# A change to a kernel

A Trainium2 kernel in raw Bass. Each change is traced through the code before it is run; then its result is given, and at the end why.

## The inputs

From the reference program:

~~~python
kernel_name = 'mk_decoder_postln_d1_seqx_r4_51a430'
~~~

The reference program's inputs, by name, type and shape:

~~~text
x: float32 [4, 1024, 256]
ctx_1024: float32 [4, 154, 256]
L0_attn_W_in: float32 [1024, 256]
L0_attn_conv_w: float32 [512, 1, 4]
L0_attn_conv_b: float32 [512]
L0_attn_W_x: float32 [33, 512]
L0_attn_A_log: float32 [512, 16]
L0_attn_D_param: float32 [512]
L0_attn_W_dt: float32 [512, 1]
L0_attn_b_dt: float32 [512]
L0_attn_W_out: float32 [256, 512]
L0_xattn_Wq: float32 [256, 16, 16]
L0_xattn_Wk: float32 [256, 16, 16]
L0_xattn_Wv: float32 [256, 16, 16]
L0_xattn_bq: float32 [16, 16]
L0_xattn_bk: float32 [16, 16]
L0_xattn_bv: float32 [16, 16]
L0_xattn_Wo: float32 [16, 16, 256]
L0_xattn_bo: float32 [256]
L0_ffn_gate_W: float32 [256, 4]
L0_ffn_gate_b: float32 [4]
L0_ffn_W1: float32 [4, 256, 256]
L0_ffn_b1: float32 [4, 256]
L0_ffn_g1: float32 [4, 256]
L0_ffn_be1: float32 [4, 256]
L0_ffn_W2: float32 [4, 256, 256]
L0_ffn_b2: float32 [4, 256]
L0_ffn_g2: float32 [4, 256]
L0_ffn_be2: float32 [4, 256]
~~~

## The kernel

This version passes the check below. Parts that the changes do not touch are left out, as marked.

~~~python
import concourse.bass as bass
from concourse import mybir
from contextlib import ExitStack
import math
import numpy as np
F32 = mybir.dt.float32
BF16 = mybir.dt.bfloat16
ALU = mybir.AluOpType
ACT = mybir.ActivationFunctionType
AX = mybir.AxisListType
P = 128
BATCH, L, DM = 4, 1024, 256
DI, NS, TAPS = 512, 16, 4
CT = DI // P
KT = DM // P
HALF = 512
TT = L // P
# ... lines 18 to 20 left out
NCH = BATCH * CPB
CTT = TC // P
PARTS = 3
BC = 2 * NS
# ... lines 25 to 27 left out
MASKS = 96
PAR_COLS = 98
NL = L // HALF
NH, HD, S = 16, 16, 154
BLK = 32
HG = P // BLK
G = NH // HG
SM = P
SR = S - SM
E = 4
TG = 4
def mamba_block(nc, x, xT, w_in, w_x, w_out, par, ident_sb, ident, sel_bc, sel_p, bc_dram, x1, ahead, s_ahead, ps, early, late, shared,
                w, ctxT):
    with ExitStack() as ctx:
        def sb(name, shape, dt=F32):
            return ctx.enter_context(nc.sbuf_tensor(name, shape, dt))
        def sem(name):
            return ctx.enter_context(nc.semaphore(name))
# ... lines 46 to 71 left out
        gate = sb("gate", [P, 2, CTT, DI])
# ... lines 73 to 93 left out
        mean = sb("mean", [P, CTT])
        var = sb("var", [P, CTT])
        lnv = sb("lnv", [P, CTT])
        rstd = sb("rstd", [P, CTT])
        newt = sb("newt", [P, CTT])
# ... lines 99 to 115 left out
        s_const = sem("s_const")
# ... lines 117 to 148 left out
        s_sum = sem("s_sum")
# ... lines 150 to 153 left out
        s_r = sem("s_r")
        s_st = sem("s_st")
        s_mv = sem("s_mv")
        s_nw = sem("s_nw")
        s_ln = sem("s_ln")
# ... lines 159 to 169 left out
        def at(i, per, more=0):
# ... lines 171 to 193 left out
        def tokens(i, more=0, count=TC):
# ... lines 195 to 549 left out
        def _(act):
# ... lines 551 to 628 left out
            def guess(k):
                act.wait_ge(s_nw, at(k, 6, 1))
                nc.scalar.activation(lnv[:, :], var[:, :], ACT.Ln).then_inc(s_ln, 1)
                act.wait_ge(s_ln, at(k, 2, 1))
                nc.scalar.activation(rstd[:, :], lnv[:, :], ACT.Exp, scale=-0.5).then_inc(s_ln, 1)
# ... lines 634 to 646 left out
            def psum_decay(i, n):
                for h in range(2):
# ... lines 649 to 651 left out
                    for e in range(2):
                        j = 2 * h + e
                        nc.scalar.activation(bank[:, e, 1:], dt_sb[:, i[1] % 2, j, 1:], ACT.Exp,
                                             scale=negA[:, j * NS + n:j * NS + n + 1]).then_inc(s_decay, 1)
# ... lines 656 to 659 left out
            def take_keys(h):
# ... lines 661 to 664 left out
                for e in range(2):
                    g = 2 * h + e
                    nc.scalar.activation(kT[:, g, :], w_ps[:, e * TC:e * TC + S], ACT.Identity,
                                         bias=w["bqk"][:, G + g:G + g + 1]).then_inc(s_kp, 1)
# ... lines 669 to 684 left out
            def take_query(v):
# ... lines 686 to 690 left out
                nc.scalar.activation(qT[:, g, half * HALF:(half + 1) * HALF], ps[:, 7 if v < G + 3 else 4, :], ACT.Identity,
                                     scale=HD ** -0.5, bias=w["bqk"][:, g:g + 1]).then_inc(s_qc, 1)
# ... lines 693 to 734 left out
            for j in range(CT):
                act.wait_ge(s_in, j // 2 + 1)
                nc.scalar.activation(xs[:, 0, j, :], b_ps[j // 2][:, (j % 2) * TC:(j % 2 + 1) * TC], ACT.Silu,
                                     bias=col("conv_b", j)).then_inc(s_xc, 1)
# ... lines 739 to 742 left out
            for j in range(CT):
                nc.scalar.activation(dt_sb[:, 0, j, :], bu_ps[2][:, 0:TC], ACT.Abs,
                                     scale=col("W_dt", j), bias=col("b_dt", j)).then_inc(s_abs, 1)
# ... lines 746 to 769 left out
        def _(pool):
# ... lines 771 to 811 left out
            def newton(k):
                pool.wait_ge(s_ln, at(k, 2, 2))
                nc.gpsimd.tensor_tensor(newt[:, :], rstd[:, :], rstd[:, :], ALU.mult).then_inc(s_nw, 1)
                pool.wait_ge(s_nw, at(k, 6, 2))
                nc.gpsimd.tensor_tensor(newt[:, :], newt[:, :], var[:, :], ALU.mult).then_inc(s_nw, 1)
                pool.wait_ge(s_nw, at(k, 6, 3))
                nc.gpsimd.tensor_scalar(newt[:, :], newt[:, :], -0.5, 1.5, ALU.mult, ALU.add).then_inc(s_nw, 1)
                pool.wait_ge(s_nw, at(k, 6, 4))
                nc.gpsimd.tensor_tensor(rstd[:, :], rstd[:, :], newt[:, :], ALU.mult).then_inc(s_nw, 1)
                pool.wait_ge(s_nw, at(k, 6, 5))
                nc.gpsimd.tensor_tensor(shift_sb[:, :], mean[:, :], rstd[:, :], ALU.mult).then_inc(s_nw, 1)
# ... lines 823 to 1013 left out
def attn_ffn_block(nc, x1, ctxT, ident_sb, w, w1, w2, ps, late, shared, bo, g2, be2, bias_rows, before, out):
    U = G * NL
    NT = TT // TG
    with ExitStack() as ctx:
        def sb(name, shape, dt=F32):
            return ctx.enter_context(nc.sbuf_tensor(name, shape, dt))
        def sem(name):
            return ctx.enter_context(nc.semaphore(name))
        wq_sb, wk_sb, wv_sb, wo_sb = (w[n] for n in ("wq", "wk", "wv", "wo"))
        bqk_sb, bv_sb, gw_sb, gb_sb = (w[n] for n in ("bqk", "bv", "gw", "gb"))
        lnp_sb = w["lnp"]
        w1_sb = sb("w1_sb", [P, KT, E * DM])
# ... lines 1026 to 1030 left out
        xa = sb("xa", [P, TT, DM])
        stage, x1T, kT, kTr, v_sb, v_rem, ctx_sb, qT, neg, oT, xt = (late[n] for n in ("stage", "x1T", "kT", "kTr", "v", "v_rem",
                                                                                     "ctx", "qT", "neg", "oT", "xt"))
        xT = x1T
        big = sb("big", [P, 2, TG, E * DM])
# ... lines 1036 to 1042 left out
        stats = sb("stats2", [P, TG * E, 6])
        mean = sb("mean2", [P, TG * E])
        var = sb("var2", [P, TG * E])
        lnv = sb("lnv2", [P, TG * E])
        rstd = sb("rstd2", [P, TG * E])
        newt = sb("newt2", [P, TG * E])
# ... lines 1049 to 1063 left out
        acc = sb("acc", [P, TT, DM])
# ... lines 1065 to 1068 left out
        s_const = sem("a_const")
        s_pre = sem("a_pre")
        s_x = sem("a_x")
        s_yt = sem("a_yt")
        s_ytc = sem("a_ytc")
# ... lines 1074 to 1081 left out
        s_r = sem("a_r")
        s_st = sem("a_st")
        s_mv = sem("a_mv")
        s_nw = sem("a_nw")
        s_ln = sem("a_ln")
        s_x2 = sem("a_x2")
# ... lines 1088 to 1093 left out
        s_l1 = sem("a_l1")
        s_l1c = sem("a_l1c")
# ... lines 1096 to 1099 left out
        s_l2c = sem("a_l2c")
        s_n2 = sem("a_n2")
        s_shift = sem("a_shift")
        s_tail = sem("a_tail")
        s_scale = sem("a_scale")
        s_gm = sem("a_gm")
        s_acc = sem("a_acc")
        s_sum = sem("a_sum")
        s_fst = sem("a_fst")
        s_fmv = sem("a_fmv")
        s_fnw = sem("a_fnw")
# ... lines 1111 to 1121 stand in the diff
        RB = TT * G // 2
# ... lines 1123 to 1130 stand in the diff
            for b in range(BATCH):
                turn(b, b + 1 < BATCH, b > 0)
# ... lines 1133 to 1139 stand in the diff
        def _(sp):
            def load_x1(b, dst, ready):
                sp.dma_start(dst, x1[bass.ds(b * L, L), :].rearrange("(t p) n -> p t n", p=P)).then_inc(ready, 16)
            def load_ctx(b):
                sp.dma_start(ctx_sb[:, :, :], ctxT[:, bass.ds(b * S, S)].rearrange("(k p) n -> p k n", p=P)).then_inc(s_ctx, 16)
            load_x1(0, xa[:, :, :], s_x)
            sp.dma_start(bo_sb[:, :], bo.partition_broadcast(P)).then_inc(s_bo, 16)
            sp.dma_start(g2_sb[:, :], g2.partition_broadcast(P)).then_inc(s_const, 16)
            sp.dma_start(be2_sb[:, :], be2.partition_broadcast(P)).then_inc(s_const, 16)
            sp.dma_start(biases[:, :, :].rearrange("p a n -> p (a n)"), bias_rows.partition_broadcast(P)).then_inc(s_const, 16)
            sp.dma_start(before_sb[:, :], before.partition_broadcast(P)).then_inc(s_const, 16)
            sp.dma_start(w1_sb[:, :, :], w1).then_inc(s_const, 16)
            sp.dma_start(w2_sb[:, :, :], w2).then_inc(s_const, 16)
            def store(b):
                sp.wait_ge(s_fin, b * TT + TT)
                sp.dma_start(out[bass.ds(b * L, L), :].rearrange("(t p) n -> p t n", p=P), acc[:, :, :]).then_inc(s_out, 16)
            def turn(b, more, tail):
                if more:
                    sp.wait_ge(s_xt, b * TRB + TRB)
# ... lines 1159 to 1161 left out
                    sp.wait_ge(s_r, b * TT + TT)
                    load_x1(b + 1, xa[:, :, :], s_x)
                if tail:
                    store(b - 1)
            turns(sp, turn)
            def store_half(b, half):
                rows, tiles = bass.ds(b * L + half * HALF, HALF), slice(half * TG, (half + 1) * TG)
                sp.dma_start(out[rows, :].rearrange("(t p) n -> p t n", p=P), acc[:, tiles, :]).then_inc(s_out, 16)
            sp.wait_ge(s_fin, (BATCH - 1) * TT + TG)
            store_half(BATCH - 1, 1)
            sp.wait_ge(s_fact, TG)
            store_half(BATCH - 1, 0)
# ... lines 1174 to 1181 stand in the diff
                                                src[:, half * TG + i, k * P:(k + 1) * P], ident_sb[:, :],
                                                start=i == 0, stop=True, is_transpose=True, skip_group_check=True)
                    last.then_inc(done, 1)
            def keys_values(b, bank):
                pe.wait_ge(s_ctx, b * 16 + 16)
                for g in range(G):
                    for k in range(KT):
                        last = nc.tensor.matmul(ps[:, bank + g // 2, (g % 2) * 256:(g % 2) * 256 + S],
# ... lines 1190 to 1245 left out
            def turn(b, more, tail):
                def scores(u):
# ... lines 1248 to 1256 left out
                    if u == 0:
                        pe.wait_ge(s_qm, 2 * b * NL + 2 * NL)
                        if tail:
                            pe.wait_ge(s_l2c, b * TT - 1)
                        pair(0).then_inc(s_s2, 1)
                        rest()
                        if tail:
                            pe.wait_ge(s_l2c, b * TT)
# ... lines 1265 to 1270 left out
                def values(u):
                    g = u // NL
# ... lines 1273 to 1275 left out
                    nc.tensor.matmul(ps[:, 5 + u % 2, :], v_rem[:, g, :], pT_rem[:, u % 2, :],
                                     start=True, stop=False, skip_group_check=True)
                    for j in range(HG):
                        last = nc.tensor.matmul(ps[BLK * j:BLK * (j + 1), 5 + u % 2, :], v_sb[:, HG * g + j, :],
                                                pT[:, HG * (u % 2) + j, :], start=False, stop=True,
                                                skip_group_check=True)
# ... lines 1282 to 1288 stand in the diff
                for u in range(U + 1):
                    if u < U:
                        scores(u)
# ... lines 1292 to 1295 left out
                    project(t, [0])
                pe.wait_ge(s_o, b * U // 2 + 3)
                for t in range(TG):
# ... lines 1299 to 1305 stand in the diff
                    context(b + 1)
                    pe.wait_ge(s_r, b * TT + TT)
                    keys_values(b + 1, 0)
# ... lines 1309 to 1314 left out
                def gate():
                    for k in range(KT):
                        for j in range(P // BLK):
                            last = nc.tensor.matmul(ps[BLK * j:BLK * (j + 1), 7, HALF - TT * BLK:HALF], gw_sb[:, k, :],
# ... lines 1319 to 1340 stand in the diff
                for what in work:
                    one_round(b + 1, what)
                if more:
                    pe.wait_ge(s_qm, 2 * (b + 1) * NL + 2 * NL - 1)
                for n in range(NT):
                    pe.wait_ge(s_n1, b * TT + TG * (n + 1))
                    def turn_tiles(c):
                        m = n * E * KT + c
                        if more and m == 2:
                            pe.wait_ge(s_qm, 2 * (b + 1) * NL + 2 * NL)
                        if m >= 3:
                            pe.wait_ge(s_hc, b * NT * E * KT + m - 2)
                        for i in range(TG):
                            last = nc.tensor.transpose(ps[:, 4 + m % 3, i * P:(i + 1) * P],
                                                       big[:, n, i, c * P:(c + 1) * P], ident_sb[:, :])
                        last.then_inc(s_h, 1)
                    for c in range(2 * KT):
                        turn_tiles(c)
                    for i in range(TG):
# ... lines 1360 to 1366 stand in the diff
                                last = nc.tensor.matmul(dst, hT[:, e * KT + k, i * P:(i + 1) * P],
                                                        w2_sb[:, e * KT + k, :], start=False, stop=k == KT - 1,
                                                        skip_group_check=True)
                            if i == 0 and e + 2 < E:
                                for k in range(KT):
# ... lines 1372 to 1395 stand in the diff
                                         ACT.Copy).then_inc(done, 1)
            def query(b, u):
                half, g = u // G, u % G
                act.wait_ge(s_q, b * U + u + 1)
                nc.scalar.activation(qT[:, g, half * HALF:(half + 1) * HALF], ps[:, 4 + g, :], ACT.Identity,
                                     scale=HD ** -0.5, bias=bqk_sb[:, g:g + 1]).then_inc(s_qc, 1)
            def final_guess(b):
                act.wait_ge(s_fnw, 5 * b + 1)
                nc.scalar.activation(flnv[:, :], fvar[:, :], ACT.Ln).then_inc(s_fln, 1)
# ... lines 1405 to 1415 stand in the diff
            def weigh_tile(b, n, i, pairs):
                if i == 0 and 0 in pairs:
                    act.wait_ge(s_shift, b * NT + (n + 1))
                for e in pairs:
                    c = i * E + e
                    tile = big[:, n, i, e * DM:(e + 1) * DM]
                    last = nc.scalar.activation(tile, tile, ACT.Identity, scale=scale2[:, n, c:c + 1],
                                                 bias=shift2[:, n, c:c + 1])
                if E - 1 in pairs:
                    last.then_inc(s_n2, 1)
            def turn(b, more, tail):
                def exps(u):
                    if u >= 2:
                        act.wait_ge(s_pv, b * U + u - 1)
                    for i in range(2):
                        act.wait_ge(s_s2, b * 3 * U + 3 * u + i + 1)
                        nc.scalar.activation(pT[:, HG * (u % 2) + 2 * i:HG * (u % 2) + 2 * i + 2, :],
                                             ps[:, 2 * i:2 * i + 2, :], ACT.Exp).then_inc(s_exp, 1)
# ... lines 1434 to 1446 stand in the diff
                for u in range(U):
                    exps(u)
                    if tail:
                        if u == 1:
                            guess(b, -1)
# ... lines 1452 to 1454 left out
                if more:
                    copy_transposed(b + 1, x1T, 4, s_xt, s_xtc)
# ... lines 1457 to 1484 stand in the diff
                        act.wait_ge(s_h, b * NT * E * KT + m + 1)
                        if n:
                            act.wait_ge(s_l2, b * TT + TG * n)
                        nc.scalar.activation(hT[:, c, :], ps[:, 4 + m % 3, :], ACT.Relu, scale=lnp_sb[:, c:c + 1],
                                             bias=lnp_sb[:, E * KT + c:E * KT + c + 1]).then_inc(s_hc, 1)
                        if n and c == E * KT // 2 - 1:
                            evict(TG * n - 1)
# ... lines 1492 to 1500 stand in the diff
                            gate_exp(b)
                    for i in range(TG):
                        t = n * TG + i
                        if t == 0 or i == TG - 1 and n + 1 < NT:
                            continue
# ... lines 1506 to 1518 stand in the diff
                    act.wait_ge(s_fsh, 1)
                    for t in range(TG):
                        nc.scalar.activation(acc[:, t, :], sum_bank(t), ACT.Identity, scale=frstd[:, t:t + 1],
                                             bias=fshift[:, t:t + 1]).then_inc(s_fact, 1)
# ... lines 1523 to 1525 left out
        def _(pool):
            def residual(b):
                pool.wait_ge(s_x, b * 16 + 16)
                nc.gpsimd.tensor_tensor(xa[:, :, :], xa[:, :, :], bo_sb[:, :].unsqueeze(1).to_broadcast([P, TT, DM]),
                                        ALU.add).then_inc(s_xb, 1)
            pool.wait_ge(s_bo, 16)
            residual(0)
            pool.wait_ge(s_const, LOADS * 16)
            def turn(b, more, tail):
# ... lines 1535 to 1545 stand in the diff
                    pool.wait_ge(s_gm, b * TT + t + 1)
                    pool.wait_ge(s_acc, b * ACB + ACB)
                    for e in range(E):
                        nc.gpsimd.tensor_tensor(acc[:, t, :], acc[:, t, :], tile[:, e * DM:(e + 1) * DM],
                                                ALU.add).then_inc(s_sum, 1)
                        pool.wait_ge(s_sum, b * TT * E + E * t + e + 1)
# ... lines 1552 to 1561 stand in the diff
                dve.wait_ge(s_mv, at + 2)
                nc.vector.tensor_tensor(w, w, w, ALU.mult).then_inc(s_mv, 1)
                dve.wait_ge(s_mv, at + 3)
                nc.vector.tensor_scalar(v, v, 1.0 / DM, LN_EPS, ALU.mult, ALU.add).then_inc(s_mv, 1)
                nc.vector.tensor_scalar(m, m, 0.5, None, ALU.mult).then_inc(s_mv, 1)
# ... lines 1567 to 1575 stand in the diff
                nc.vector.tensor_tensor(w, w, v, ALU.mult).then_inc(s_nw, 1)
                dve.wait_ge(s_nw, at + 3)
                nc.vector.tensor_scalar(w, w, -0.5, 1.5, ALU.mult, ALU.add).then_inc(s_nw, 1)
                dve.wait_ge(s_nw, at + 4)
                nc.vector.tensor_tensor(r, r, w, ALU.mult).then_inc(s_nw, 1)
                dve.wait_ge(s_nw, at + 5)
            def final_aggregate(b):
                at = 6 * b
                m, v, w, st = fmean[:, :], fvar[:, :], fnewt[:, :], fstats[:, :, :]
                dve.wait_ge(s_fst, (b + 1) * TT)
                nc.vector.tensor_tensor(m, st[:, :, 1], st[:, :, 4], ALU.add).then_inc(s_fmv, 1)
                nc.vector.tensor_tensor(w, st[:, :, 1], st[:, :, 4], ALU.subtract).then_inc(s_fmv, 1)
                nc.vector.tensor_tensor(v, st[:, :, 2], st[:, :, 5], ALU.add).then_inc(s_fmv, 1)
# ... lines 1589 to 1591 left out
                nc.vector.tensor_scalar(v, v, 1.0 / DM, LN_EPS, ALU.mult, ALU.add).then_inc(s_fmv, 1)
                nc.vector.tensor_scalar(m, m, 0.5, None, ALU.mult).then_inc(s_fmv, 1)
                dve.wait_ge(s_fmv, at + 5)
                nc.vector.scalar_tensor_tensor(out=v, in0=w, scalar=0.25, in1=v, op0=ALU.mult,
                                               op1=ALU.add).then_inc(s_fnw, 1)
            def final_newton(b):
                at = 5 * b
                v, r, w = fvar[:, :], frstd[:, :], fnewt[:, :]
                dve.wait_ge(s_fln, 2 * b + 2)
                nc.vector.tensor_tensor(w, r, r, ALU.mult).then_inc(s_fnw, 1)
                dve.wait_ge(s_fnw, at + 2)
                nc.vector.tensor_tensor(w, w, v, ALU.mult).then_inc(s_fnw, 1)
                dve.wait_ge(s_fnw, at + 3)
                nc.vector.tensor_scalar(w, w, -0.5, 1.5, ALU.mult, ALU.add).then_inc(s_fnw, 1)
                dve.wait_ge(s_fnw, at + 4)
                nc.vector.tensor_tensor(r, r, w, ALU.mult).then_inc(s_fnw, 1)
                dve.wait_ge(s_fnw, at + 5)
            def keys_values(b, bank):
# ... lines 1610 to 1620 left out
                for j in range(HG):
                    rows = slice(BLK * j, BLK * j + SR)
                    nc.vector.tensor_tensor(
                        v_rem[rows, :, BLK * j:BLK * (j + 1)], ps[rows, bank + 3, 0:P].rearrange("p (g c) -> p g c", c=BLK),
                        bv_sb[rows, :].rearrange("p (g j c) -> p g j c", j=HG, c=BLK)[:, :, j, :],
                        ALU.add).then_inc(s_kvc, 1)
# ... lines 1627 to 1632 left out
            def round_neg(b, half, base):
                dve.wait_ge(s_mt, b * NL + half + 1)
                for g in range(0, G, G // 2):
                    q = qT[:, g:g + G // 2, half * HALF:(half + 1) * HALF]
# ... lines 1637 to 1643 left out
            def measure(b, n, i, ready):
                dve.wait_ge(ready, b * TT + (TG * n + i + 1))
# ... lines 1646 to 1652 stand in the diff
                                        wgt[:, TG * n:TG * (n + 1), :].rearrange("p t e -> p (t e)"),
                                        ALU.mult).then_inc(s_scale, 1)
                dve.wait_ge(s_scale, b * NT + (n + 1))
                nc.vector.scalar_tensor_tensor(out=shift2[:, n, :], in0=mean[:, :], scalar=-1.0, in1=scale2[:, n, :],
                                               op0=ALU.mult, op1=ALU.mult).then_inc(s_shift, 1)
            def normalise(n, i):
                for e in range(E):
                    c = i * E + e
                    tile = big[:, n, i, e * DM:(e + 1) * DM]
                    last = nc.vector.tensor_scalar(tile, tile, mean[:, c:c + 1], rstd[:, c:c + 1],
                                                   ALU.subtract, ALU.mult)
                last.then_inc(s_n1, 1)
            def final_stats(b, t):
                dve.wait_ge(s_sum, b * TT * E + E * (t + 1))
                nc.vector.bn_stats(fstats[:, t, :], acc[:, t, :]).then_inc(s_fst, 1)
            def final(b):
                for t in range(TT):
                    nc.vector.tensor_scalar(acc[:, t, :], acc[:, t, :], fmean[:, t:t + 1], frstd[:, t:t + 1],
                                            ALU.subtract, ALU.mult).then_inc(s_fin, 1)
            def gate_scores(b):
                dve.wait_ge(s_gate, b + 1)
                nc.vector.transpose(raw_sc[:, :, :].rearrange("p t i -> p (t i)"), ps[:, 7, HALF - TT * BLK:HALF]).then_inc(s_gt, 1)
                dve.wait_ge(s_gt, b + 1)
                nc.vector.tensor_tensor(sc[:, :, :], raw_sc[:, :, 0:E],
                                        gb_sb[:, :].unsqueeze(1).to_broadcast([P, TT, E]), ALU.add).then_inc(s_gd, 1)
            def gate_ranks(b):
                gd = b * GDB
                dve.wait_ge(s_gd, gd + 1)
                own = sc[:, :, :].unsqueeze(3).to_broadcast([P, TT, E, E])
                other = sc[:, :, :].unsqueeze(2).to_broadcast([P, TT, E, E])
                nc.vector.tensor_reduce(smax[:, :], sc[:, :, :], AX.X, ALU.max).then_inc(s_gd, 1)
                nc.vector.tensor_tensor(cmp1[:, :, :, :], other, own, ALU.is_gt).then_inc(s_gd, 1)
                nc.vector.tensor_tensor(cmp2[:, :, :, :], other, own, ALU.is_equal).then_inc(s_gd, 1)
                dve.wait_ge(s_gd, gd + 2)
                nc.vector.tensor_tensor(wgt[:, :, :], sc[:, :, :], smax[:, :].unsqueeze(2).to_broadcast([P, TT, E]),
                                        ALU.subtract).then_inc(s_gd, 1)
                flat1 = cmp1[:, :, :, :].rearrange("p t e f -> p t (e f)")
                flat2 = cmp2[:, :, :, :].rearrange("p t e f -> p t (e f)")
                dve.wait_ge(s_gd, gd + 4)
                nc.vector.tensor_tensor(flat2, flat2, before_sb[:, :].unsqueeze(1).to_broadcast([P, TT, E * E]),
                                        ALU.mult).then_inc(s_gd, 1)
                dve.wait_ge(s_gd, gd + 6)
                nc.vector.tensor_tensor(flat1, flat1, flat2, ALU.add).then_inc(s_gd, 1)
                dve.wait_ge(s_gd, gd + 7)
                nc.vector.tensor_reduce(rank[:, :, :].rearrange("p t e -> p (t e)"),
                                        cmp1[:, :, :, :].rearrange("p t e f -> p (t e) f"), AX.X,
                                        ALU.add).then_inc(s_gd, 1)
            def gate_weights(b):
                gd = b * GDB
                dve.wait_ge(s_ge, b + 1)
                dve.wait_ge(s_gd, gd + 8)
                nc.vector.scalar_tensor_tensor(out=wgt[:, :, :], in0=rank[:, :, :], scalar=1.5, in1=wgt[:, :, :],
                                               op0=ALU.is_lt, op1=ALU.mult).then_inc(s_gd, 1)
                dve.wait_ge(s_gd, gd + 9)
                nc.vector.tensor_reduce(wsum[:, :], wgt[:, :, :], AX.X, ALU.add).then_inc(s_gd, 1)
                dve.wait_ge(s_gd, gd + 10)
                nc.vector.reciprocal(wsum[:, :], wsum[:, :]).then_inc(s_gd, 1)
                dve.wait_ge(s_gd, gd + 11)
                nc.vector.tensor_tensor(wgt[:, :, :], wgt[:, :, :], wsum[:, :].unsqueeze(2).to_broadcast([P, TT, E]),
                                        ALU.mult).then_inc(s_gd, 1)
            def turn(b, more, tail):
                def residual(b):
                    dve.wait_ge(s_out, b * 16 + 16)
                    for t in range(TT):
                        nc.vector.tensor_scalar(acc[:, t, :], xt[:, t, :], 2.0, None, ALU.mult).then_inc(s_acc, 1)
                pieces = [(e, t) for e in range(E) for t in range(TT)]
                def bias(count):
                    dve.wait_ge(s_gd, b * GDB + GDB)
                    for e, t in [pieces.pop(0) for _ in range(count)]:
                        dve.wait_ge(s_acc, b * ACB + TT * e + t + 1)
                        nc.vector.scalar_tensor_tensor(out=acc[:, t, :], in0=be2_sb[:, e * DM:(e + 1) * DM],
                                                       scalar=wgt[:, t, e:e + 1], in1=acc[:, t, :], op0=ALU.mult,
                                                       op1=ALU.add).then_inc(s_acc, 1)
                def attend(u):
# ... lines 1727 to 1738 left out
                    if g % 2:
                        dve.wait_ge(s_div, b * U + u + 1)
                        nc.vector.transpose(oT[:, g // 2, half * HALF:(half + 1) * HALF], packed[:, half, :]).then_inc(s_o, 1)
                for u in range(U):
                    if tail and u == 0:
                        for i in range(TG):
                            measure(b - 1, NT - 1, i, s_l2c)
                        aggregate(b, -1)
                    if tail and u == 1:
                        weigh(b - 1, NT - 1)
                    attend(u)
# ... lines 1750 to 1776 stand in the diff
                    if work and slot >= SKIP:
                        one_round(b + 1, work.pop(0))
                for t in range(TT):
                    advance(2 * t)
                    if t == TT - 1:
                        normalise(0, TG - 1)
# ... lines 1783 to 1808 stand in the diff
                    gate_ranks(b)
                    residual(b)
                    gate_weights(b)
                    bias(TT)
                    for i in range(TG):
                        measure(b, 0, i, s_l2c)
                    aggregate(b, 1 + NT)
                    bias(TT)
# ... lines 1817 to 1830 stand in the diff
                    dve.wait_ge(s_n2, b * TT + t + 1)
                    nc.vector.tensor_tensor(tile, tile, g2_sb[:, :], ALU.mult).then_inc(s_tail, 1)
                def sum_stats(t):
                    dve.wait_ge(s_psum, ORDER.index(t) + 1)
# ... lines 1835 to 1850 stand in the diff
                final_aggregate(b)
                final_newton(b)
                nc.vector.scalar_tensor_tensor(out=fshift[:, :], in0=fmean[:, :], scalar=-1.0, in1=frstd[:, :],
                                               op0=ALU.mult, op1=ALU.mult).then_inc(s_fsh, 1)
                for t in range(TG, TT):
                    nc.vector.tensor_scalar(acc[:, t, :], sum_bank(t), fmean[:, t:t + 1], frstd[:, t:t + 1],
# ... lines 1857 to 1859 left out
            last_tail(BATCH - 1)
def decoder_block(nc, x, xT, w_in, w_x, w_out, par, ident, sel_bc, sel_p, ctxT, wq, wk, wv, wo, bo, bqk, bv,
# ... lines 1862 to 1865 left out
    with ExitStack() as ctx:
        ident_sb = ctx.enter_context(nc.sbuf_tensor("ident_sb", [P, P], F32))
# ... lines 1868 to 1870 left out
        ps = ctx.enter_context(nc.psum_tensor("ps", [P, 8, HALF], F32))
        def area(name, size):
            return ctx.enter_context(nc.sbuf_tensor(name, [P, size], F32))
# ... lines 1874 to 1888 left out
        late = dict(zip(("stage", "x1T", "kT", "kTr", "v", "v_rem"),
                        views(weights, (TT, DM), (KT, L), (G, S), (G, P), (NH, BLK), (G, P))))
        late["ctx"] = ctx.enter_context(nc.sbuf_tensor("ctx_sb", [P, KT, S], F32))
# ... lines 1892 to 1917 left out
    before = np.tri(E, k=-1, dtype=np.float32).reshape(E * E)
# ... lines 1919 to 1967 left out
~~~

## The check

Each version is built for the chip and then run in the instruction-level simulator with its race detector on. The run must end, and the outputs must be finite and agree with the reference within bounds. A version can fail by a data race, a semaphore race, a deadlock, NaN or inf, wrong values, a read of memory that it has not written, or a refusal by the build. The simulator fills memory that was never written with NaN and refuses most reads of bytes that still belong to an earlier tile.

## Change 1, to the kernel above

~~~diff
--- before.py
+++ after.py
@@ -1111,11 +1111,13 @@
         s_fln = sem("a_fln")
         s_fin = sem("a_fin")
         s_fsh = sem("a_fsh")
+        s_fill = sem("a_fill")
         s_fact = sem("a_fact")
         s_psum = sem("a_psum")
         s_out = sem("a_out")
         TRB = KT * NL
         NORMS = 1 + 2 * NT
+        LAST = BATCH - 1
         STB = TG * E
         NWB, LNB, NMB, MVB = 5 * NORMS, 2 * NORMS, 6 * NORMS, TT + STB * (NORMS - 1)
         KVB, GDB, ACB = 2 + 2 * HG, 12, TT * (E + 1)
@@ -1123,8 +1125,9 @@
         HB = RB // 2
         block = ctx.enter_context(nc.Block())
         LOADS = 6
-        POOLED = 2
-        ORDER = [0, 1, TT - 1] + list(range(POOLED, TT - 1))
+        POOL_TILES = (0, 1, 3)
+        TAIL_TILES = (2, TT - 1, 4, 5, 6)
+        ORDER = [0, 1, 2, 3, TT - 1, 4, 5, 6]
         EARLY = G
         SKIP = 2
         def turns(eng, turn):
@@ -1133,7 +1136,14 @@
         def sum_bank(t):
             return ps[:, (4 + t) % TT, 0:DM]
         def tail_count(t):
-            return E + ORDER.index(t) - POOLED + 1
+            i = TAIL_TILES.index(t)
+            return i + 1 + (E if i else 0)
+        def work_bank(b, t):
+            return 2 * ((t + b // LAST) % 2)
+        def moments(b, n):
+            if b == LAST and n >= 0:
+                return TG * (n + 1) if n < 2 else TT + STB * (n - 1)
+            return TT + STB * n if n >= 0 else 0
         def rounds():
             return [("max", r) for r in range(HB)] + [("neg", 0)] + [("max", r) for r in range(HB, RB)] + [("neg", 1)]
         @block.sync
@@ -1174,8 +1184,8 @@
             sp.wait_ge(s_out, 32 + BATCH * 16)
         @block.tensor
         def _(pe):
-            def transposes(src, bank, done):
-                for u in range(NL * KT):
+            def transposes(src, bank, done, units=range(NL * KT)):
+                for u in units:
                     half, k = u // KT, u % KT
                     for i in range(TG):
                         last = nc.tensor.matmul(ps[:, bank + u, i * P:(i + 1) * P],
@@ -1282,7 +1292,7 @@
                     last.then_inc(s_pv, 1)
                 def project(t, groups):
                     for g in groups:
-                        last = nc.tensor.matmul(ps[:, t % 4, 0:DM], oT[:, g, t * P:(t + 1) * P], wo_sb[:, g, :],
+                        last = nc.tensor.matmul(ps[:, t % 4 if more else t, 0:DM], oT[:, g, t * P:(t + 1) * P], wo_sb[:, g, :],
                                                 start=g == 0, stop=g == G // 2 - 1)
                     if g == G // 2 - 1:
                         last.then_inc(s_proj, 1)
@@ -1299,7 +1309,8 @@
                     project(t, [1])
                 pe.wait_ge(s_o, b * U // 2 + 4)
                 for t in range(TG, TT):
-                    pe.wait_ge(s_r, b * TT + t - 3)
+                    if more:
+                        pe.wait_ge(s_r, b * TT + t - 3)
                     project(t, range(G // 2))
                 work = rounds() if more else []
                 if more:
@@ -1319,22 +1330,36 @@
                                                     xT[:, k, :].rearrange("p (t q i) -> p t q i", q=P // BLK, i=BLK)[:, :, j, :],
                                                     start=k == 0, stop=k == KT - 1, skip_group_check=True)
                     last.then_inc(s_gate, 1)
-                pe.wait_ge(s_x2, b * TT + TT)
-                transposes(xt, 0, s_yt)
-                pe.wait_ge(s_ytc, b * TRB + TRB)
                 if more:
+                    pe.wait_ge(s_x2, b * TT + TT)
+                    transposes(xt, 0, s_yt)
+                    pe.wait_ge(s_ytc, b * TRB + TRB)
                     pe.wait_ge(s_qc, (b + 1) * U + U)
-                gate()
+                    gate()
+                else:
+                    pe.wait_ge(s_r, b * TT + TG)
+                    for bank in range(2, 4):
+                        last = nc.tensor.matmul(ps[:, bank, :], ident_sb[:, :], w1_sb[:, 0, 0:HALF], start=True, stop=True)
+                    last.then_inc(s_fill, 1)
+                    pe.wait_ge(s_x2, b * TT + TG)
+                    transposes(xt, 0, s_yt, range(KT))
+                    pe.wait_ge(s_ytc, b * TRB + KT)
                 for t in range(TT):
+                    if not more and t == TG - 1:
+                        pe.wait_ge(s_x2, b * TT + TT)
+                        transposes(xt, 2, s_yt, range(KT, NL * KT))
+                    if not more and t == TG:
+                        pe.wait_ge(s_ytc, b * TRB + TRB)
+                        gate()
                     pe.wait_ge(s_pre, b * 2 * TT + t + 1)
                     for h in range(2):
-                        dst = ps[:, 2 * (t % 2) + h, :]
+                        dst = ps[:, work_bank(b, t) + h, :]
                         for k in range(KT):
                             last = nc.tensor.matmul(dst, xT[:, k, t * P:(t + 1) * P], w1_sb[:, k, h * HALF:(h + 1) * HALF],
                                                     start=False, stop=k == KT - 1, skip_group_check=True)
                         if h == 1:
                             last.then_inc(s_l1, 1)
-                        if t == 0 and h == 0:
+                        if more and t == 0 and h == 0:
                             pe.wait_ge(s_gd, b * GDB + 1)
                         if work and 2 * t + h >= SKIP:
                             one_round(b + 1, work.pop(0))
@@ -1360,7 +1385,7 @@
                         t = n * TG + i
                         pe.wait_ge(s_pre, b * 2 * TT + (TT + t + 1))
                         for e in range(E):
-                            dst = ps[:, 2 * (t % 2) + e // 2, (e % 2) * DM:(e % 2 + 1) * DM]
+                            dst = ps[:, work_bank(b, t) + e // 2, (e % 2) * DM:(e % 2 + 1) * DM]
                             if i == 0:
                                 pe.wait_ge(s_hc, b * NT * E * KT + E * KT * n + KT * (e + 1))
                             for k in range(KT):
@@ -1372,24 +1397,31 @@
                                     turn_tiles((e + 2) * KT + k)
                         last.then_inc(s_l2, 1)
             def last_sums(b):
+                def first_term(t):
+                    nc.tensor.matmul(sum_bank(t), ident_sb[:, :], acc[:, t, :], start=True, stop=False,
+                                     skip_group_check=True)
                 pe.wait_ge(s_acc, b * ACB + ACB)
                 for t in ORDER:
-                    if t < POOLED:
-                        pe.wait_ge(s_gm, b * TT + t + 1)
+                    if t < 2:
+                        first_term(t)
+                    if t == 2:
+                        pe.wait_ge(s_l2c, b * TT + TT)
+                        for late in ORDER[2:]:
+                            first_term(late)
+                    if t in POOL_TILES:
+                        pe.wait_ge(s_gm, b * TT + POOL_TILES.index(t) + 1)
                     else:
-                        pe.wait_ge(s_l2c, b * TT + TT)
                         pe.wait_ge(s_tail, tail_count(t))
-                    nc.tensor.matmul(sum_bank(t), ident_sb[:, :], acc[:, t, :], start=True, stop=False)
                     for e in range(E):
                         last = nc.tensor.matmul(sum_bank(t), ident_sb[:, :], big[:, t // TG, t % TG, e * DM:(e + 1) * DM],
-                                                start=False, stop=e == E - 1)
+                                                start=False, stop=e == E - 1, skip_group_check=True)
                     last.then_inc(s_psum, 1)
             turns(pe, turn)
             last_sums(BATCH - 1)
         @block.scalar
         def _(act):
-            def copy_transposed(b, dst, bank, ready, done):
-                for u in range(NL * KT):
+            def copy_transposed(b, dst, bank, ready, done, units=range(NL * KT)):
+                for u in units:
                     half, k = u // KT, u % KT
                     act.wait_ge(ready, b * TRB + u + 1)
                     nc.scalar.activation(dst[:, k, half * HALF:(half + 1) * HALF], ps[:, bank + u, :],
@@ -1405,11 +1437,13 @@
                 act.wait_ge(s_fln, 2 * b + 1)
                 nc.scalar.activation(frstd[:, :], flnv[:, :], ACT.Exp, scale=-0.5).then_inc(s_fln, 1)
             def guess(b, n):
-                cols = STB if n else TT
+                cols = slice(0, STB if n else TT)
+                if b == LAST and 0 <= n < NL:
+                    cols = slice(TG * n, TG * (n + 1))
                 act.wait_ge(s_nw, b * NWB + (5 * n + 1))
-                nc.scalar.activation(lnv[:, 0:cols], var[:, 0:cols], ACT.Ln).then_inc(s_ln, 1)
+                nc.scalar.activation(lnv[:, cols], var[:, cols], ACT.Ln).then_inc(s_ln, 1)
                 act.wait_ge(s_ln, b * LNB + (2 * n + 1))
-                nc.scalar.activation(rstd[:, 0:cols], lnv[:, 0:cols], ACT.Exp, scale=-0.5).then_inc(s_ln, 1)
+                nc.scalar.activation(rstd[:, cols], lnv[:, cols], ACT.Exp, scale=-0.5).then_inc(s_ln, 1)
             def gate_exp(b):
                 act.wait_ge(s_gd, b * GDB + 5)
                 nc.scalar.activation(wgt[:, :, :], wgt[:, :, :], ACT.Exp).then_inc(s_ge, 1)
@@ -1434,13 +1468,15 @@
                     act.wait_ge(s_s2, b * 3 * U + 3 * u + 3)
                     nc.scalar.activation(pT_rem[:, u % 2, :], ps[:, 4 + 3 * (u % 2), :], ACT.Exp).then_inc(s_exp, 1)
                 def preset(t):
-                    if t < 2:
-                        act.wait_ge(s_ytc, b * TRB + TRB)
+                    if t == 0 and not more:
+                        act.wait_ge(s_fill, 1)
+                    elif t < 2:
+                        act.wait_ge(s_ytc, b * TRB + (TRB if more else KT))
                     elif t < TT + 2:
                         act.wait_ge(s_l1c, b * TT + t - 1)
                     else:
                         act.wait_ge(s_l2c, b * TT + t - TT - 1)
-                    nc.scalar.activation(ps[:, 2 * (t % 2):2 * (t % 2) + 2, :],
+                    nc.scalar.activation(ps[:, work_bank(b, t):work_bank(b, t) + 2, :],
                                          biases[:, t // TT, :].rearrange("p (a n) -> p a n", a=2),
                                          ACT.Copy).then_inc(s_pre, 1)
                 left = [(t // TG, t % TG, pairs) for t in range(TG - 2, TT) for pairs in ((0, 1), (2, 3))] if tail else []
@@ -1457,28 +1493,38 @@
                     guess(b, 0)
                     for u in range(U):
                         query(b + 1, u)
+                    copy_transposed(b, xT, 0, s_yt, s_ytc)
+                    if b == 0:
+                        act.wait_ge(s_const, LOADS * 16)
+                    preset(0)
+                    preset(1)
+                    if tail:
+                        final_guess(b - 1)
                 else:
                     guess(b, 0)
-                copy_transposed(b, xT, 0, s_yt, s_ytc)
-                if b == 0:
-                    act.wait_ge(s_const, LOADS * 16)
-                preset(0)
-                preset(1)
-                if tail:
-                    final_guess(b - 1)
+                    preset(0)
+                    copy_transposed(b, xT, 0, s_yt, s_ytc, range(KT))
+                    preset(1)
+                    guess(b, 1)
                 for t in range(TT):
                     act.wait_ge(s_l1, b * TT + t + 1)
+                    if not more:
+                        act.wait_ge(s_sum, (b - 1) * TT * E + E * (t + 1))
                     nc.scalar.activation(big[:, t // TG, t % TG, :].rearrange("p (a n) -> p a n", a=2),
-                                         ps[:, 2 * (t % 2):2 * (t % 2) + 2, :], ACT.Copy).then_inc(s_l1c, 1)
+                                         ps[:, work_bank(b, t):work_bank(b, t) + 2, :], ACT.Copy).then_inc(s_l1c, 1)
+                    if t == TG and not more:
+                        guess(b, 2)
                     preset(t + 2)
-                    if t == 1 and not more:
-                        gate_exp(b)
-                    if t == TG:
+                    if t == TG - 2 and not more:
+                        copy_transposed(b, xT, 2, s_yt, s_ytc, range(KT, NL * KT))
+                    if t == TG - 1 and not more:
+                        final_guess(b - 1)
+                    if t == TG and more:
                         guess(b, 1)
                 def evict(t):
                     act.wait_ge(s_l2, b * TT + t + 1)
                     nc.scalar.activation(big[:, t // TG, t % TG, :].rearrange("p (a n) -> p a n", a=2),
-                                         ps[:, 2 * (t % 2):2 * (t % 2) + 2, :], ACT.Copy).then_inc(s_l2c, 1)
+                                         ps[:, work_bank(b, t):work_bank(b, t) + 2, :], ACT.Copy).then_inc(s_l2c, 1)
                 for n in range(NT):
                     for c in range(E * KT):
                         m = n * E * KT + c
@@ -1492,9 +1538,9 @@
                     if n:
                         preset(TT + TG * n + 1)
                         if not more:
-                            guess(b, 3)
+                            guess(b, 4)
                     else:
-                        guess(b, 2)
+                        guess(b, 2 if more else 3)
                         evict(0)
                         preset(TT + 2)
                         if more:
@@ -1506,13 +1552,15 @@
                         evict(t)
                         if t + 2 < TT:
                             preset(TT + t + 2)
+                        if t == 1 and not more:
+                            gate_exp(b)
                         if t == TG and more:
                             guess(b, 3)
                         if t > TG and (t - TG - 1 < TG - 2 or not more):
                             weigh_tile(b, 0, t - TG - 1, range(E))
                 if not more:
+                    guess(b, 5)
                     weigh_tile(b, 0, TG - 1, range(E))
-                    guess(b, 4)
                     for i in range(TG - 1):
                         weigh_tile(b, NT - 1, i, range(E))
                     final_guess(b)
@@ -1535,11 +1583,11 @@
                 if more:
                     pool.wait_ge(s_x2, b * TT + TT)
                     residual(b + 1)
-                for t in range(TT if more else POOLED):
+                for t in range(TT) if more else POOL_TILES:
                     tile = big[:, t // TG, t % TG, :]
                     pool.wait_ge(s_n2, b * TT + t + 1)
                     if more and t == TT - 1:
-                        pool.wait_ge(s_x2, (b + 1) * TT + 1)
+                        pool.wait_ge(s_x2, (b + 1) * TT + (TT if b + 1 == LAST else 1))
                     nc.gpsimd.tensor_tensor(tile, tile, g2_sb[:, :], ALU.mult).then_inc(s_gm, 1)
                     if not more:
                         continue
@@ -1552,10 +1600,10 @@
             turns(pool, turn)
         @block.vector
         def _(dve):
-            def aggregate(b, n, count=STB):
+            def aggregate(b, n, cols=slice(0, STB)):
                 at = b * NMB + 6 * n
-                m, v, w, st = mean[:, 0:count], var[:, 0:count], newt[:, 0:count], stats[:, 0:count, :]
-                dve.wait_ge(s_st, b * MVB + (TT + STB * n if n >= 0 else 0))
+                m, v, w, st = mean[:, cols], var[:, cols], newt[:, cols], stats[:, cols, :]
+                dve.wait_ge(s_st, b * MVB + moments(b, n))
                 nc.vector.tensor_tensor(m, st[:, :, 1], st[:, :, 4], ALU.add).then_inc(s_mv, 1)
                 nc.vector.tensor_tensor(w, st[:, :, 1], st[:, :, 4], ALU.subtract).then_inc(s_mv, 1)
                 nc.vector.tensor_tensor(v, st[:, :, 2], st[:, :, 5], ALU.add).then_inc(s_mv, 1)
@@ -1567,9 +1615,9 @@
                 dve.wait_ge(s_mv, at + 5)
                 nc.vector.scalar_tensor_tensor(out=v, in0=w, scalar=0.25, in1=v, op0=ALU.mult,
                                                op1=ALU.add).then_inc(s_nw, 1)
-            def newton(b, n, cols=STB):
+            def newton(b, n, cols=slice(0, STB)):
                 at = b * NWB + 5 * n
-                v, r, w = var[:, 0:cols], rstd[:, 0:cols], newt[:, 0:cols]
+                v, r, w = var[:, cols], rstd[:, cols], newt[:, cols]
                 dve.wait_ge(s_ln, b * LNB + (2 * n + 2))
                 nc.vector.tensor_tensor(w, r, r, ALU.mult).then_inc(s_nw, 1)
                 dve.wait_ge(s_nw, at + 2)
@@ -1646,7 +1694,7 @@
                 for e in range(E):
                     nc.vector.bn_stats(stats[:, i * E + e, :], big[:, n, i, e * DM:(e + 1) * DM]).then_inc(s_st, 1)
             def weigh(b, n):
-                newton(b, 1 + NT + n)
+                newton(b, 1 + NT + n + b // LAST)
                 if b:
                     dve.wait_ge(s_n2, (b - 1) * TT + TG * (n + 1))
                 nc.vector.tensor_tensor(scale2[:, n, :], rstd[:, :],
@@ -1750,27 +1798,48 @@
                 if b == 0:
                     dve.wait_ge(s_const, LOADS * 16)
                 dve.wait_ge(s_xb, b + 1)
-                for t in range(TT):
+                def join(t):
                     dve.wait_ge(s_proj, b * TT + t + 1)
-                    nc.vector.tensor_tensor(xt[:, t, :], xa[:, t, :], ps[:, t % 4, 0:DM], ALU.add).then_inc(s_r, 1)
+                    nc.vector.tensor_tensor(xt[:, t, :], xa[:, t, :], ps[:, t % 4 if more else t, 0:DM],
+                                            ALU.add).then_inc(s_r, 1)
                     dve.wait_ge(s_r, b * TT + t + 1)
                     nc.vector.bn_stats(stats[:, t, :], xt[:, t, :]).then_inc(s_st, 1)
-                aggregate(b, 0, TT)
-                newton(b, 0, TT)
-                for t in range(TT):
+                def finish(t):
                     nc.vector.tensor_scalar(xt[:, t, :], xt[:, t, :], mean[:, t:t + 1], rstd[:, t:t + 1],
                                             ALU.subtract, ALU.mult).then_inc(s_x2, 1)
                 if more:
+                    for t in range(TT):
+                        join(t)
+                    aggregate(b, 0, slice(0, TT))
+                    newton(b, 0, slice(0, TT))
+                    for t in range(TT):
+                        finish(t)
                     keys_values(b + 1, 0)
+                else:
+                    for t in range(TG):
+                        join(t)
+                    aggregate(b, 0, slice(0, TG))
+                    newton(b, 0, slice(0, TG))
+                    for t in range(TG):
+                        finish(t)
+                    for t in range(TG, TT):
+                        join(t)
+                    aggregate(b, 1, slice(TG, TT))
+                    newton(b, 1, slice(TG, TT))
+                    for t in range(TG, TT):
+                        finish(t)
                 work = rounds() if more else []
                 for r in range(EARLY if more else 0):
                     one_round(b + 1, work.pop(0), base=0)
-                if tail:
+                def finished():
                     for t in range(TT):
                         final_stats(b - 1, t)
                     final_aggregate(b - 1)
-                gate_scores(b)
-                if tail:
+                if more and tail:
+                    finished()
+                if more:
+                    gate_scores(b)
+                if more and tail:
                     final_newton(b - 1)
                     final(b - 1)
                 def advance(slot):
@@ -1783,26 +1852,25 @@
                     if t:
                         measure(b, (t - 1) // TG, (t - 1) % TG, s_l1c)
                     if t == TG:
-                        aggregate(b, 1)
+                        aggregate(b, 1 + b // LAST)
                     advance(2 * t + 1)
                     if t == TG:
-                        newton(b, 1)
+                        if not more:
+                            gate_scores(b)
+                        newton(b, 1 + b // LAST)
                     if TG <= t < TT - 1:
                         normalise(0, t - TG)
-                    if not more:
-                        if t == 1:
-                            gate_ranks(b)
-                        elif t == 2:
-                            gate_weights(b)
-                        elif t == 3:
-                            residual(b)
-                        elif t >= TG:
-                            bias(2)
+                    if t == TG - 1 and not more:
+                        finished()
                 while work:
                     advance(2 * TT)
                 measure(b, 1, TG - 1, s_l1c)
-                aggregate(b, 2)
-                newton(b, 2)
+                aggregate(b, 2 + b // LAST)
+                if not more:
+                    final_newton(b - 1)
+                    final(b - 1)
+                    gate_ranks(b)
+                newton(b, 2 + b // LAST)
                 for i in range(TG):
                     normalise(1, i)
                 if more:
@@ -1817,14 +1885,17 @@
                     weigh(b, 0)
                     bias(2 * TT)
                 else:
-                    bias(14)
+                    gate_weights(b)
+                    residual(b)
+                    bias(10)
                     for i in range(TG - 1):
                         measure(b, 0, i, s_l2c)
                     bias(6)
                     measure(b, 0, TG - 1, s_l2c)
-                    aggregate(b, 1 + NT)
+                    aggregate(b, 2 + NT)
                     bias(4)
                     weigh(b, 0)
+                    bias(12)
             def last_tail(b):
                 def gain(t):
                     tile = big[:, t // TG, t % TG, :]
@@ -1835,16 +1906,17 @@
                     nc.vector.bn_stats(fstats[:, t, :], sum_bank(t)).then_inc(s_fst, 1)
                 for i in range(TG):
                     measure(b, NT - 1, i, s_l2c)
-                aggregate(b, 2 * NT)
+                aggregate(b, 1 + 2 * NT)
+                gain(2)
                 weigh(b, NT - 1)
                 for e in range(E):
                     tile, c = big[:, NT - 1, TG - 1, e * DM:(e + 1) * DM], (TG - 1) * E + e
                     nc.vector.tensor_scalar(tile, tile, mean[:, c:c + 1], scale2[:, NT - 1, c:c + 1],
                                             ALU.subtract, ALU.mult).then_inc(s_tail, 1)
-                dve.wait_ge(s_tail, E)
+                dve.wait_ge(s_tail, E + 1)
                 tile = big[:, NT - 1, TG - 1, :]
                 nc.vector.tensor_tensor(tile, tile, g2_sb[:, :], ALU.mult).then_inc(s_tail, 1)
-                for t, done in ((2, ()), (3, (0, 1)), (4, (7,)), (5, (2,)), (6, (3, 4, 5, 6))):
+                for t, done in ((4, (0, 1)), (5, (2, 3)), (6, (7, 4, 5, 6))):
                     gain(t)
                     for p in done:
                         sum_stats(p)
~~~

### Trace

1. Hunks in order.
 - Setup: new semaphore `s_fill`, `LAST` = 3, `POOL_TILES`, `TAIL_TILES`, a new `ORDER`, `tail_count`, `work_bank` and `moments`.
 - PE: `transposes` takes `units`. In the last turn `project` uses bank t, the x-transposes are split, `s_fill` matmuls hit banks 2 and 3, and `gate` moves to t=4. `last_sums` is reordered.
 - ACT: `copy_transposed` units, `guess` column slices, `preset` and `evict` banks, a wait on `s_sum`, and moved `guess`, `gate_exp` and `final_guess`.
 - Pool: tiles 0, 1, 3 and a larger `s_x2` wait.
 - DVE: `aggregate`/`newton` slices, split join/finish, moved gate, final and bias work, a new tail.

2. Constants: TT=8, TG=4, NT=2, E=4, KT=NL=2, TRB=4, NORMS=5, ACB=40, U=8. For b<3, `b // LAST` is 0, so `work_bank` is the old `2 * (t % 2)` and norm indices keep their values. For b=3, even t uses banks 2–3 and odd t banks 0–1. Only the last turn differs, apart from Pool's wait.

3. Do six norms fit counters sized for five? In b=3, n runs 0 (tiles 0–3), 1 (tiles 4–7), 2, 3, 4, 5. `weigh` uses `1 + NT + n + b // LAST` = 4, 5; `aggregate` uses `2 + NT` = 4 and `1 + 2 * NT` = 5; `guess` is called with 0 to 5. The overrun exists only in the last batch, so nothing follows it. `moments` gives 4, 8, 24, 40, 56, 72. `s_st` grows by 4, 4, then 16 per four `measure` calls, the same sums. For n=-1 it gives 0 as before. Slices: n=0 is 0:4, n=1 is 4:8, on both ACT and DVE. Closed.

4. Projection into banks 4–7: is anyone still there? Before t=4 PE runs `pe.wait_ge(s_o, b * U // 2 + 4)`, and the fourth `s_o` comes from u=7's `oT` transpose, the end of attention for that batch. The lines that read the value banks are left out; the data path into `oT` implies they precede it. Banks 0–3 are written by t=0..3 only, so dropping `s_r` waits removes no reuse: each tile has its own bank, and `join` reads bank t.

5. Written-bits for `start=False` layer one. In b=3, t=0 accumulates on banks 2, 3 onto a bias copied by ACT. The Trainium skill's PSUM page says ACT writes leave the bits alone and a matmul without the start flag adds only where the bit is set. Are they set on all 512 columns? The fill matmul covers `ps[:, bank, :]`, 128 rows by 512, for banks 2 and 3. Banks 0 and 1 are covered by four fp32 transposes of 128 columns; the first clears, all four set. The fill waits `s_r` = b*8+4, after joins 0–3 have read those banks; `preset(0)` waits `s_fill`. `preset(1)` waits `s_ytc` b*4+2, after ACT's copies. `preset(2)` waits `s_l1c` b*8+1, the evacuation of tile 0 from the same banks 2–3. Closed.

6. The second transposes: `bank + u` = 2+2, 2+3, so banks 4 and 5, and ACT copies from `bank + u` with the same 2. PE waits `s_x2` b*8+8, after joins 4–7. xT columns 512–1023 are used from t=4, after `pe.wait_ge(s_ytc, b * TRB + TRB)`; t=0..3 need only half 0, covered by `b * TRB + KT`. The gate follows the full wait and writes bank 7 columns 256–511, free since join 7. The later `turn_tiles` banks 4, 5, 6 are free by the same waits.

7. Deadlock around these moves? ACT: `guess(b,0)`, `preset(0)`, copies, `preset(1)`, `guess(b,1)`, loop. DVE reaches n=1 after four finishes, and all projections are already issued. ACT t=2 copies, presets tile 4, then waits `s_yt` b*4+3, which PE gives at the top of t=3 after `s_x2`; preset(3) is already done. ACT t=3 copies, then `final_guess(2)` needs DVE's `finished()`, placed at DVE t=3 after `measure` of tile 2 (`s_l1c` 3). DVE t=4 measures tile 3, aggregates n=2, waits for the gate (PE t=4 top), then `newton` needs `guess(b,2)` at ACT t=4, after `s_l1` 5, for which preset(4) was issued at ACT t=2. No cycle.

8. Pool's batch-2 tile 7 now waits `s_x2` = 3*8+8 = 32. ACT's new wait asks for `s_sum` of tile t of batch 2; tile 7's sum thus needs finishes 4–7 of batch 3. Those need `guess(b,1)`, ahead of ACT's loop, and `residual(3)`, which Pool issues before its tile loop. `finished()` at DVE t=3 comes after all finishes. No cycle. That ACT wait also replaces the ordering lost with `pe.wait_ge(s_gd, ...)`: it covers the last of four Pool reads of `big` tile t before overwriting it.

9. After the loop. DVE: aggregate n=3, `final_newton(2)` (`s_fln` from ACT t=3), `final`, `gate_ranks`, `newton` n=3. ACT: `guess(b,3)` after the first eight hT copies, which need normalise(0,·) already done; then evictions 0, 1 and `gate_exp` on `s_gd` gd+5, issued by DVE ahead of `newton`. `gate_weights` then finds `s_ge`. `residual(3)` waits for the batch-2 store, which needs `final(2)`, already issued. Gate increments: 1+7+4 = 12 = GDB. Bias pieces: 10+6+4+12 = 32 = E*TT, so `s_acc` reaches 8+32 = 40. `measure(b, 0, TG - 1)` needs evict(3), which ACT does at c=3 of n=1; that needs `s_n1` of tiles 4–7, already issued by DVE. Closed.

10. `guess(b,5)` now precedes `weigh_tile(b, 0, 3)`. DVE reaches `aggregate(5)` after `bias(12)` and `s_l2c` 8, both independent of that tile. `gain(2)` then waits `s_n2` 3; ACT weighs tiles 0–2 at t=5, 6, 7, before `guess(b,5)`. So it holds. `rstd` being overwritten is harmless, since `weigh_tile` reads `scale2` and `shift2`.

11. Tail counts. `s_tail`: gain(2)=1, four scalings reach 5 (`E + 1`), gain of tile 7 gives 6, tiles 4, 5, 6 give 7, 8, 9. `tail_count`: 2→1, 7→1+1+4=6, 4→7, 5→8, 6→9. Pool: `s_gm` 1, 2, 3 for tiles 0, 1, 3, matching `POOL_TILES.index(t) + 1`; Pool's tile 3 waits `s_n2` 4. All eight tiles get the gain exactly once.

12. Sum banks: tiles 0, 1 use 4, 5; tiles 2, 3 use 6, 7; 7 uses 3; 4, 5, 6 use 0, 1, 2. Banks 4–6 were last read by ACT hT copies, waited through `s_hc` before layer two. Banks 0–3 need evictions; `s_l2c` TT is waited before the late first terms. Bank 7's gate read precedes `s_acc` 40. One group per bank, so the starts clear nobody else's bits. DVE stats wait in `ORDER`: 0, 1 after gain 4; 2, 3 after 5; 7, 4, 5, 6 after 6. PE position 4 needs only Pool; positions 5–8 need `s_tail` 6–9, all issued earlier on DVE. `late` in `last_sums` is a local name.

13. Nothing found breaks. The riskiest new access is the bias preset into banks 2–3 without preceding transposes, closed by the full-bank fill and `act.wait_ge(s_fill, 1)`. The remaining doubt is left-out attention code around banks 4–7. The forecast is a pass.

Verdict before the run: it passes the check (chance of passing: 86 in 100).

### Result

The version passed the check.

## Why change 1 passed

A near version failed with a data race:

~~~text
RaceCondition: Single-core race (core 0)
WRITE(big) without proper synchronization with prior op READ(big) which is Pool instruction #649, but this WRITE is only synchronized with Pool instructions through #647.
Prior Instruction I-15902 :  PL TensorTensor wait:S[a_acc]>=120 out=[dt.float32@acc_set:[[2048, 128], [1, 256]]] in=[dt.float32@acc_set:[[2048, 128], [1, 256]], dt.float32@big_set:[[8192, 128], [1, 256]]] op=AluOpType.add  update:S[a_sum]++1
Current Instruction I-15525 : ACT Activation wait:S[a_l1]>=25 out=[dt.float32@big_set:[[8192, 128], [1, 1024]]] in=[dt.float32@ps_set+1024:[[4096, 128], [1, 1024]], 0, 1, 0] func=ActivationFunctionType.Copy  update:S[a_l1c]++1
~~~

From that version to this one:

~~~diff
--- before.py
+++ after.py
@@ -1509,4 +1509,6 @@
                 for t in range(TT):
                     act.wait_ge(s_l1, b * TT + t + 1)
+                    if not more:
+                        act.wait_ge(s_sum, (b - 1) * TT * E + E * (t + 1))
                     nc.scalar.activation(big[:, t // TG, t % TG, :].rearrange("p (a n) -> p a n", a=2),
                                          ps[:, work_bank(b, t):work_bank(b, t) + 2, :], ACT.Copy).then_inc(s_l1c, 1)
~~~

The riskiest spot is the reuse of `big` at the batch 2 to batch 3 hand-over. ACT's layer-one copy of batch 3 writes tile t, whose batch-2 contents Pool adds into `acc` with four reads.

Before the change, PE's `pe.wait_ge(s_gd, b * GDB + 1)` ran ahead of the `s_l1` increment. DVE raised that `s_gd` in `gate_scores(b)`, after `final_stats` had waited for every `s_sum` of the previous batch. The change limits the wait to `more` and moves `gate_scores` and `finished()` into the last turn's loop, so batch 3's first copies lose that order.

The line `act.wait_ge(s_sum, (b - 1) * TT * E + E * (t + 1))` restores it: 68 for t=0 and 96 for t=7, counts Pool reaches only after the fourth read of that tile.

The near version lacks just this line. Its message names the Pool add (`S[a_acc]>=120`, batch 2: 2·40+40) against the ACT copy (`S[a_l1]>=25`, batch 3, t=0: 24+1), ordered only through Pool #647 while the read is #649. The deciding rule comes from the message and the code: an overwrite must be ordered after the last read, here by a wait that covers it. The Trainium skill likewise says that engines meet only through semaphores.

The trace in hindsight. The forecast was right. Step 8 decided it: it saw that the new ACT wait "replaces the ordering lost with" PE's `s_gd` wait, and that it covers the last of the four Pool reads; the near version's race confirms this. It also checked that batch 2's last sums do not wait on ACT's loop, and the run settles that there is no deadlock.

Step 4 rested on left-out attention lines for the readers of the value banks. The pass settles that doubt for the simulator. Step 5's claim about written-bits agrees with the PSUM page; a chip run was not run.

To carry over. When a late stage of one batch is moved past the next batch's first writes, find which removed or moved wait had covered the old reads of the shared buffer, and check that a new wait covers the last read of each tile without depending on the writer's own loop.
